# A change to a kernel

A Trainium2 kernel in Tile. Each change is traced through the code before it is run; then its result is given, and at the end why.

## The inputs

From the reference program:

~~~python
kernel_name = 'mk_conv_preact_d1_conv_nchw256_8b64b0'
def setup_inputs(seed: int = 0):
    np.random.seed(seed)
    _w = jnp.asarray
    def _rec_inputs():
        import jax
        import jax.numpy as jnp
        _gk = jax.random.key(seed)
        x = 7.22e-05 + 1 * jax.random.normal(jax.random.fold_in(_gk, 1), (32, 256, 32, 32), jnp.float32)
        return x
    x = _rec_inputs()
    def _L0_conv_setup():
        import jax, jax.numpy as jnp
        import numpy as np
        N_HEADS = 8
        EMBED_C = 256
        OUT_C = 256
        MASK_CENTER = True
        def _to_multihead(t):
            B, C, S = t.shape
            return jnp.transpose(t.reshape(B, N_HEADS, C // N_HEADS, S), (0, 1, 3, 2))
        key = jax.random.key(seed)
        ks = jax.random.split(key, 5)
        B, C, H, W = (32, 256, 32, 32)
        x = jax.random.normal(ks[0], (B, C, H, W), dtype=jnp.float32)
        s = 1.0 / np.sqrt(C)
        q_w = jax.random.normal(ks[1], (EMBED_C, C), dtype=jnp.float32) * s
        q_b = jax.random.normal(ks[2], (EMBED_C,), dtype=jnp.float32) * s
        kv_w = jax.random.normal(ks[3], (EMBED_C + OUT_C, C), dtype=jnp.float32) * s
        kv_b = jax.random.normal(ks[4], (EMBED_C + OUT_C,), dtype=jnp.float32) * s
        return {'x': x, 'q_w': q_w, 'q_b': q_b, 'kv_w': kv_w, 'kv_b': kv_b}
    _L0_conv_all = _L0_conv_setup()
    _L0_conv_in = {k: v for k, v in _L0_conv_all.items() if k in ('q_w', 'q_b', 'kv_w', 'kv_b', )}
    del _L0_conv_all
    return {
        "x": x,
        "L0_conv_q_w": _L0_conv_in["q_w"],
        "L0_conv_q_b": _L0_conv_in["q_b"],
        "L0_conv_kv_w": _L0_conv_in["kv_w"],
        "L0_conv_kv_b": _L0_conv_in["kv_b"],
    }
~~~

## The kernel

This version passes the check below. Parts that the changes do not touch are left out, as marked.

~~~python
import math
from contextlib import ExitStack
import concourse.bass as bass
import concourse.tile as tile
from concourse import mybir
from concourse.masks import make_identity
from concourse._compat import with_exitstack
F32 = mybir.dt.float32
I32 = mybir.dt.int32
AF = mybir.ActivationFunctionType
ALU = mybir.AluOpType
AX = mybir.AxisListType
ENG = mybir.EngineType
PSUM = bass.MemoryType.PSUM
P = 128
HD = 32
CPG = 8
HALF = 512
MASKED = -10000.0
LOWEST = -1.0e30
SUM_MIN = 1.0e-20
SUM_MAX = 1.0e20
HALFBANK = HALF // 2
SHORT = 3 * P
ROW = 64
KEYS = 64
@with_exitstack
def tile_norm_attention_residual(
    ctx: ExitStack,
    tc: tile.TileContext,
    x: bass.AP,
    q_w: bass.AP,
    q_b: bass.AP,
    kv_w: bass.AP,
    kv_b: bass.AP,
    out: bass.AP,
):
    nc = tc.nc
    B, C, H, W = x.shape
    S = H * W
    NG = C // P
    NB = S // P
    NH = S // HALF
    BPH = HALF // P
    SCALE = 1.0 / math.sqrt(HD)
    const = ctx.enter_context(tc.tile_pool(name="const", bufs=1))
    x_in = x.rearrange("b (g p) h w -> b p g (h w)", p=P)
    x_out = out.rearrange("b (g p) h w -> b p g (h w)", p=P)
    ident = const.tile([P, P], F32, name="ident")
    make_identity(nc, ident)
    ones = const.tile([P, 1], F32, name="ones")
    nc.gpsimd.memset(ones, 1.0)
    power = const.tile([P, NG], F32, name="power")
    nc.gpsimd.memset(power, -0.5)
    pick = const.tile([P, HD], F32, name="pick")
    nc.gpsimd.memset(pick, 1.0)
    avg = const.tile([P, P // CPG, CPG], F32, name="avg")
    nc.gpsimd.memset(avg, 1.0 / CPG)
    nc.gpsimd.affine_select(
        out=avg, in_=avg, pattern=[[-CPG, P // CPG], [0, CPG]],
        compare_op=ALU.is_ge, fill=0.0, base=0, channel_multiplier=1,
# ... lines 62 to 67 left out
    in_range = const.tile([P, ROW], F32, name="in_range")
    nc.gpsimd.memset(in_range, 1.0)
    inv_last = const.tile([P, 4, HALF // HD], F32, name="inv_last")
    place = const.tile([P, 1], mybir.dt.uint32, name="place")
    nc.gpsimd.iota(place, pattern=[[0, 1]], base=0, channel_multiplier=1)
    group_of = const.tile([P, 1], mybir.dt.uint32, name="group_of")
    nc.vector.tensor_scalar(group_of, place, 3, None, ALU.logical_shift_right)
    eps = const.tile([P, 1], F32, name="eps")
    nc.gpsimd.memset(eps, 1e-5)
    wT = const.tile([P, NG, 3 * C], F32, name="wT")
    qk_bias = const.tile([P, 2, NG], F32, name="qk_bias")
    v_bias_col = const.tile([P, NG], F32, name="v_bias_col")
    def unshifted():
        live = {}
        bank_free = [tc.alloc_semaphore(f"bank_free_{k}") for k in range(2)]
        begun = tc.alloc_semaphore("begun")
        xpool = tc.alloc_tile_pool(name="xpool", bufs=4)
        def load_part(b, g, cols):
            if (g, cols.start) == (0, 0):
                live["x", b] = xpool.tile([P, NG, S], F32, tag="x", name=f"x_{b}")
            nc.sync.dma_start(out=live["x", b][:, g, cols], in_=x_in[b, :, g, cols])
        def load(b):
            width = S if b else HALF
            for g in range(NG):
                for at in range(0, S, width):
                    load_part(b, g, slice(at, at + width))
        load(0)
        work = tc.alloc_tile_pool(name="work", bufs=2)
        qkpool = tc.alloc_tile_pool(name="qkpool", bufs=2)
        epool = tc.alloc_tile_pool(name="epool", bufs=3)
        small = tc.alloc_tile_pool(name="small", bufs=2)
        dram = tc.alloc_tile_pool(name="dram", bufs=2, space=bass.MemoryType.DRAM)
        ps_s = tc.alloc_tile_pool(name="ps_s", bufs=2, space=PSUM)
        ps_t = tc.alloc_tile_pool(name="ps_t", bufs=1, space=PSUM)
        ps_o = tc.alloc_tile_pool(name="ps_o", bufs=1, space=PSUM)
        pools = [xpool, work, qkpool, epool, small, dram, ps_s, ps_t, ps_o]
        def lone(name):
            return ps_o.tile([P, HALF], F32, tag="acc", name=name)
        def room(name):
            at = live.pop("room", None)
            if at is None:
                at = ps_s.tile([P, 2, HALF], F32, tag="sT", name=name)
                live["room"] = at
                return at[:, 0, :]
            return at[:, 1, :]
        def load_weights(junk):
            arrived = live["arrived"] = tc.alloc_semaphore("arrived")
            nc.scalar.activation(junk, live["x", 0][:, 0, HALF : HALF + 1], AF.Identity)
            nc.scalar.sem_inc(arrived, 1)
            nc.sync.wait_ge(arrived, 1)
            for n, w in enumerate((q_w, kv_w[0:C], kv_w[C : 2 * C])):
                live["wn", n] = epool.tile([P, 4, SHORT], F32, tag=f"eh{n}", bufs=1, name=f"wn_{n}")[:, :NG, :C]
                nc.sync.dma_start(out=live["wn", n], in_=w.rearrange("(o p) c -> p o c", p=P))
            nc.sync.dma_start(out=qk_bias[:, 0, :], in_=q_b.rearrange("(g p) -> p g", p=P))
            nc.sync.dma_start(out=qk_bias[:, 1, :], in_=kv_b[0:C].rearrange("(g p) -> p g", p=P))
            nc.sync.dma_start(out=v_bias_col, in_=kv_b[C : 2 * C].rearrange("(g p) -> p g", p=P))
        def turn_weights(n):
            wn = live["wn", n]
            pt = ps_s.tile([P, 2, HALF], F32, tag="sT", name=f"wt_{n}")
            for cc in range(NG):
                for o in range(NG):
                    nc.tensor.transpose(pt[:, cc, o * P : (o + 1) * P], wn[:, o, cc * P : (cc + 1) * P], ident)
            nc.scalar.copy(wT[:, :, n * C : (n + 1) * C], pt[:, :, :C])
        def keep_busy(n, width=P):
            pt = ps_s.tile([P, 2, HALF], F32, tag="sT", name="busy")
            for _ in range(n):
                nc.tensor.matmul(pt[:width, 0, :width], lhsT=ident[:, :width], rhs=ident[:, :width], start=True, stop=True)
        def product(out, lhsT, rhs, start=True, stop=True, more=1):
            for c in range(P // HD):
                part, n = slice(HD * c, HD * (c + 1)), more if c == 0 else 1
                width = rhs.shape[-1] // n
                for k in range(n):
                    cols = slice(k * width, (k + 1) * width)
                    nc.tensor.matmul(
                        out[part, cols], lhsT=lhsT[:, part], rhs=rhs[:, cols], start=start, stop=stop, skip_group_check=True
                    )
        def blocks(tokens, s, turned=False):
            of = tokens.rearrange("p (n t) -> p n t", t=P)[:, s::2, :]
            return of[:, :, ::-1] if turned else of
        def norm_channels(b, g):
            if g == 0:
                live["mv", b] = small.tile([P, NG, 2], F32, tag="mv", name=f"mv_{b}")
                live["st", b] = small.tile([P, NG, NH * 6], F32, tag="st", bufs=1, name=f"st_{b}")
            st = live["st", b][:, g, :].rearrange("p (c s) -> p c s", c=NH)
            for c in range(NH):
                nc.vector.bn_stats(st[:, c, :], live["x", b][:, g, c * HALF : (c + 1) * HALF])
            if b == 0:
                nc.vector.bn_aggr(live["mv", b][:, g, :], st)
        def norm_gather(b):
            n = NH * 6
            each = live["each", b] = dram.tile([P, NG * n], F32, tag="st", name=f"each_{b}")
            nc.sync.dma_start(out=each, in_=live.pop(("st", b)).rearrange("p g s -> p (g s)"))
        def norm_spread(b):
            n = NH * 6
            eight = small.tile([P, HALF], F32, tag="turned", bufs=1, name=f"eight_{b}")[:, : CPG * NG * n]
            live["eight", b] = eight.rearrange("p (c g s) -> p c g s", c=CPG, g=NG)
            nc.gpsimd.indirect_dma_start(
                eight, None, live["each", b].rearrange("(m c) s -> m (c s)", c=CPG),
                bass.IndirectOffsetOnAxis(ap=group_of[:, 0:1], axis=0),
            )
        def norm_groups(b):
            for g in range(NG):
                nc.vector.bn_aggr(live["mv", b][:, g, :], live["eight", b][:, :, g, :])
            mv = live["mv", b]
            live["minus_mean", b] = small.tile([P, NG], F32, tag="mean", name=f"mean_{b}")
            nc.vector.tensor_scalar(live["minus_mean", b], mv[:, :, 0], -1.0, None, ALU.mult)
            live["rstd", b] = small.tile([P, NG], F32, tag="rstd", name=f"rstd_{b}")
            nc.vector.tensor_scalar(live["rstd", b], mv[:, :, 1], 1e-5, None, ALU.add)
        def norm_mean(b):
            mv = live["mv", b]
            pm = lone(f"pm_{b}")
            product(pm[:, :NG], avg, mv[:, :, 0])
            live["dev", b] = small.tile([P, NG], F32, tag="dev", bufs=1, name=f"dev_{b}")
            nc.vector.tensor_sub(live["dev", b], mv[:, :, 0], pm[:, :NG])
            mean = small.tile([P, NG], F32, tag="mean", name=f"mean_{b}")
            nc.scalar.activation(mean, pm[:, :NG], AF.Identity, scale=-1.0)
            live["minus_mean", b] = mean
        def norm_deviation(b):
            mv, dev = live["mv", b], live["dev", b]
            nc.vector.tensor_mul(dev, dev, dev)
            nc.vector.tensor_add(dev, dev, mv[:, :, 1])
        def norm_variance(b):
            pv = lone(f"pv_{b}")
            product(pv[:, :NG], avg, live.pop(("dev", b)))
            rstd = small.tile([P, NG], F32, tag="rstd", name=f"rstd_{b}")
            live["rstd", b] = rstd
            nc.vector.tensor_scalar_add(rstd, pv[:, :NG], 1e-5)
        def norm_rstd(b):
            rstd = live["rstd", b]
            nc.gpsimd.tensor_tensor(rstd, rstd, power, ALU.pow)
            if b == 0:
                return
            live["shift", b] = small.tile([P, NG], F32, tag="shift", name=f"shift_{b}")
            nc.gpsimd.tensor_tensor(live["shift", b], live["minus_mean", b], rstd, ALU.mult)
        def norm_apply(b, hf, g, which=(0, 1)):
            if (g, which[0]) == (0, 0):
                live["xn", b, hf] = work.tile([P, NG, HALF], F32, tag="xn", bufs=2, name=f"xn_{b}_{hf}")
            xn, xt = live["xn", b, hf][:, g, :], live["x", b][:, g, hf * HALF : (hf + 1) * HALF]
            rstd = live["rstd", b][:, g : g + 1]
            for s in which:
                to, of = blocks(xn, s), blocks(xt, s, s == 1)
                if (b, hf, s) == (0, 0, 1):
                    nc.scalar.activation(to, live["less_mean"][:, g], AF.Identity, scale=rstd)
                elif b == 0:
                    nc.vector.tensor_scalar(to, of, live["minus_mean", b][:, g : g + 1], rstd, ALU.add, ALU.mult)
                else:
                    nc.scalar.activation(to, of, AF.Identity, bias=live["shift", b][:, g : g + 1], scale=rstd)
        def project_qk(b, g, n, hf, bank=room):
            key = ("qk"[n], b, g)
            if hf == 0:
                live[key] = qkpool.tile([P, S], F32, tag="qk"[n], name=f"{'qk'[n]}_{b}_{g}")
            cols = slice(hf * HALF, (hf + 1) * HALF)
            pp = bank(f"pp_{b}_{g}_{n}_{hf}")
            for cc in range(NG):
                product(
                    pp, wT[:, cc, n * C + g * P : n * C + (g + 1) * P], live["xn", b, hf][:, cc, :],
                    start=cc == 0, stop=cc == NG - 1, more=2 if (g, n, cc) == (0, 0, NG - 1) else 1,
                )
            nc.scalar.activation(
                live[key][:, cols], pp, AF.Identity, bias=qk_bias[:, n, g : g + 1], scale=(SCALE, 1.0)[n],
            )
        def project_v(b, n, bank=room):
            if n == 0:
                live["v", b] = work.tile([P, NB, C], F32, tag="v", name=f"v_{b}")
            pp = bank(f"ppv_{b}_{n}").rearrange("p (s c) -> p s c", c=C)
            hf, at = divmod(2 * n * P, HALF)
            for s in range(2):
                tokens = slice(at + s * P, at + (s + 1) * P)
                for cc in range(NG):
                    product(
                        pp[:, s, :], live["xn", b, hf][:, cc, tokens], wT[:, cc, 2 * C : 3 * C], start=cc == 0, stop=cc == NG - 1,
                    )
            nc.scalar.copy(live["v", b][:, 2 * n : 2 * n + 2, :], pp)
        def projections(b):
            def qk(n, g, hf, *bank):
                return lambda: project_qk(b, g, n, hf, *bank)
            def v(n, *bank):
                return lambda: project_v(b, n, *bank)
            early = [lone] if b == 0 else []
            return [
                qk(0, 0, 0, *early), qk(1, 0, 0), qk(0, 0, 1, *early), v(0), qk(1, 0, 1), qk(0, 1, 0, lone),
                qk(1, 1, 0), v(1), v(2), v(3), qk(0, 1, 1), qk(1, 1, 1, lone),
            ]
        def both(label, kb, first, width, at=0):
            return [(label, c, at, kb, first, width) for c in (0, KEYS)]
        def row(kb, blocks, more=()):
            return [
                ("o", 0, 0, kb + 1, (kb + 1) * P, KEYS), ("o", KEYS, 0, kb + 1, (kb + 1) * P, P),
                ("e", 0, KEYS, kb, kb * P, blocks * P),
                ("e", KEYS, P, kb, kb * P + KEYS, blocks * P - KEYS),
            ] + list(more)
        def pieces(i):
            kb, first, short, _, _ = VISITS[i]
            ops = {}
            for j in range(4):
                for label, c, at, k, q, width in short:
                    at += j * SHORT
                    while width:
# ... lines 266 to 268 left out
                        at, q, width = at + n, q + n, width - n
                for label, a, b in (("L", 0, HALF), ("La", 0, HALFBANK), ("Lb", HALFBANK, HALF)):
                    ops[j, label, None] = [(j, c, None, a, kb, first + a, b - a) for c in (0, KEYS)]
            return ops
        def program(i):
            named = pieces(i)
            order, waits = [], 0
            for word in VISITS[i][4].split():
                if word == "W":
                    order.append(waits)
                    waits += 1
                else:
                    j, label = int(word[0]), word[1:]
                    key = (j, label, None) if label[0] == "L" else (j, label[:-1], int(label[-1]))
                    order += named[key]
            raised = {}
            for n, op in enumerate(order):
                if isinstance(op, int) or op[2] is None:
                    continue
                later = [
                    m for m in range(n + 1, len(order))
                    if not isinstance(order[m], int) and order[m][2] == op[2] and order[m][0] != op[0]
                ]
# ... lines 292 to 300 left out
        def score(b, g, to, op):
            j, c, _, at, kb, first, width = op
            rows = slice(HD * j, HD * (j + 1))
            return nc.tensor.matmul(
                to[c : c + KEYS, at : at + width], lhsT=live["k", b, g][rows, kb * P + c : kb * P + c + KEYS],
                rhs=live["q", b, g][rows, first : first + width], start=True, stop=True, skip_group_check=True,
            )
        def select(to, of, odd):
            nc.gpsimd.affine_select(
                out=to, in_=of, pattern=[[0, 4], [(1, -1)[odd], P]], compare_op=ALU.is_gt, fill=0.0, base=0,
                channel_multiplier=(-1, 1)[odd],
            )
        def mask(b, g, i):
            e, eh = live["e", b, g, "L", i], live["e", b, g, "H", i]
            if i == 0:
                select(e[:, :, :P], e[:, :, :P], 0)
                nc.gpsimd.memset(e[0:1, :, 0:1], 1.0)
                select(eh[:, :, :P], eh[:, :, :P], 1)
            elif i < 4:
                square = epool.tile([P, 4, 2 * P], F32, tag="d", bufs=3, name=f"diagonal_{b}_{g}_{i}")
                live["e", b, g, "D", i] = square
                for s in range(2):
                    select(square[:, :, s * P : (s + 1) * P], eh[:, :, (1 - s) * KEYS : (3 - s) * KEYS], s)
        def scores(b, v):
            g, i = divmod(v, len(VISITS))
            name = f"{b}_{g}_{i}"
            _, _, short, sooner, _ = VISITS[i]
            order, ends, begin = PROGRAMS[i]
            wide = max(at + width for _, _, at, _, _, width in short)
            e = epool.tile([P, 4, HALF], F32, tag="e0" if i < 2 else "e", bufs=4 if i < 2 else 3, name=f"e_{name}")
            eh = epool.tile([P, 4, SHORT], F32, tag=f"eh{(b * N + v) % 3}", bufs=1, name=f"eh_{name}")
            heads = [sooner, [j for j in range(4) if j not in sooner]]
            banks = [ps_s.tile([P, 2, HALF], F32, tag="sT", name=f"sT_{name}_{a}") for a in range(2)]
            tri = ps_t.tile([P, 3 * HALF], F32, tag="tri", name=f"tri_{name}")
            long_of = {j: banks[a][:, n, :] for a in range(2) for n, j in enumerate(heads[a])}
            first, rest = [], []
            for n, op in enumerate(order):
                if isinstance(op, int):
                    live["free", op] = live.get(("free", op), 0) + list(ends.values()).count(op)
                    wait = nc.tensor.wait_ge(bank_free[op], live["free", op])
                    for ins in first:
                        tc.declare_no_dep(wait.ins, ins.ins, reason="the semaphore orders them")
                    continue
                ins = score(b, g, long_of[op[0]] if op[2] is None else tri, op)
                if n in ends:
                    ins.then_inc(bank_free[ends[n]], 1)
                if op[2] is not None:
                    if n < begin:
                        tc.no_tile_sem_insts.add(ins.ins.name)
                        first.append(ins)
                    else:
                        rest.append(ins)
            for lo in rest:
                for ins in first:
                    tc.declare_no_dep(lo.ins, ins.ins, reason="the semaphore orders them")
            for a in range(2):
                step = heads[a][1] - heads[a][0]
                nc.scalar.activation(e[:, heads[a][0] : heads[a][1] + 1 : step, :], banks[a], AF.Exp)
            if v == N - 3:
                nc.scalar.sem_inc(begun, 1)
            exp = nc.scalar.activation(
                eh[:, :, :wide], tri.rearrange("p (j q) -> p j q", q=SHORT)[:, :, :wide], AF.Exp
            )
            for ins in first:
                tc.add_to_no_dep_group(f"first_{name}", ins.ins)
                tc.add_to_no_dep_group("first", ins.ins)
            tc.declare_no_dep(exp.ins, group=f"first_{name}", reason="through the last products")
            tc.declare_fence(exp.ins, group=f"first_{name}")
            live["e", b, g, "L", i], live["e", b, g, "H", i] = e, eh
            mask(b, g, i)
        def tile_of(b, g, at):
            kind, i, cols = at
            return live["e", b, g, kind, i][:, :, cols]
        def values(b, v, part):
            g, i = divmod(v, len(VISITS))
            hf, *parts = PRODUCTS[i]
            total = sum(map(len, parts))
            for n, (at, kb, of) in enumerate(parts[part], part * len(parts[0])):
                first, last = FIRST[hf] == i and n == 0, LAST[hf] == i and n == total - 1
                if first:
                    live["acc"] = lone(f"acc_{b}_{g}_{hf}")
                acc, e = live["acc"], tile_of(b, g, at)
                for j in range(4):
                    h = 4 * g + j
                    nc.tensor.matmul(
                        acc[HD * j : HD * (j + 1), of], lhsT=live["v", b][:, kb, h * HD : (h + 1) * HD],
                        rhs=e[:, j, :], start=first, stop=last, skip_group_check=True,
                    )
            if part and LAST[hf] == i:
                if (b, g, hf) == (B - 1, NG - 1, NH - 1):
                    live["num", b, NH * g + hf] = acc
                else:
                    num = work.tile([P, HALF], F32, tag="num", bufs=8, name=f"num_{b}_{g}_{hf}")
                    nc.scalar.copy(num, acc)
                    live["num", b, NH * g + hf] = num
        def add_keys(b, v):
            g, i = divmod(v, len(VISITS))
            for to, at in ADDS[i]:
                to = tile_of(b, g, to)
                nc.vector.tensor_add(to, to, tile_of(b, g, at))
            hf = PRODUCTS[i][0]
            if LAST[hf] == i:
                live["sum", b, g, hf] = live["e", b, g, "L", hf]
        def fold(b, n, rows):
            total = live["sum", b, *divmod(n, NH)]
            if (n, rows) == (1, HD):
                nc.gpsimd.drain()
            if (n, rows) == (1, 2 * HD):
                nc.gpsimd.wait_ge(begun, b + 1)
            nc.gpsimd.dma_start(out=total[:rows], in_=total[rows : 2 * rows], accum_op=ALU.add)
        def stack(b, n):
            if n == 0:
                live["folded", b] = work.tile([P, 4, HALF], F32, tag="folded", bufs=1, name=f"folded_{b}")
            total = live.pop(("sum", b, *divmod(n, NH)))
            nc.sync.dma_start(out=live["folded", b][n * HD : (n + 1) * HD], in_=total[:HD])
        def sum_folded(b, heads):
            if heads.start == 0:
                live["rows", b] = small.tile([P, ROW], F32, tag="rows", name=f"rows_{b}")
            for j in heads:
                turned = small.tile([P, HALF], F32, tag="turned", bufs=1, name=f"turned_{b}_{j}")
                nc.vector.transpose(turned, live["folded", b][:, j, :])
                nc.vector.tensor_reduce(
                    live["rows", b][:, j * HALF // HD : (j + 1) * HALF // HD],
                    turned.rearrange("p (k r) -> p k r", r=HD), AX.X, ALU.add,
                )
        def sum_keys(pd, e, of, start=True, stop=True):
            for j in range(4):
                nc.tensor.matmul(
                    pd[HD * j : HD * (j + 1), of], lhsT=pick, rhs=e[:, j, :],
                    start=start, stop=stop, skip_group_check=True,
                )
        def sums(n, parts, more=True):
            start = ("pd", n) not in live
            if start:
                live["pd", n] = room(f"pd_{n}")
            for k, (at, of) in enumerate(parts):
                sum_keys(
                    live["pd", n], tile_of(B - 1, n // NH, at), of, start and k == 0, k == len(parts) - 1 and not more
                )
            if n == 3:
                live["den", n] = live["pd", n]
            elif not more:
                live["den", n] = small.tile([P, HALF], F32, tag="den", bufs=2, name=f"den_{n}")
                nc.scalar.copy(live["den", n], live["pd", n])
        def check(rows, least, most):
            nc.vector.scalar_tensor_tensor(in_range, rows, least, in_range, ALU.is_ge, ALU.mult)
            nc.vector.scalar_tensor_tensor(in_range, rows, most, in_range, ALU.is_le, ALU.mult)
        def invert(b):
            rows = live["rows", b]
            check(rows, SUM_MIN, SUM_MAX)
            inv = small.tile([P, ROW], F32, tag="inv", name=f"inv_{b}")
            nc.vector.reciprocal(inv, rows)
            turned = small.tile([P, ROW], F32, tag="inv_turned", name=f"inv_turned_{b}")
            nc.vector.transpose(turned, inv)
            spread = live["spread", b] = dram.tile([2, 4, 2, HALF], F32, tag="inv", name=f"inverses_{b}")
            nc.sync.dma_start(
                out=spread.rearrange("a n j (m c) -> (n j m) a c", c=HD), in_=turned.rearrange("p (a c) -> p a c", a=2),
            )
        def with_scores(ahead=0):
            v = live["visit"]
            more = [n for i in range(v + 1, v + 1 + ahead) for n in PROGRAMS[i % len(VISITS)][1].values()]
            nc.sync.wait_ge(bank_free[0], live["free", 0] + more.count(0))
        def spread_inverses(b, h):
            if h == 0:
                live["rb", b] = work.tile([P, 4, HALF], F32, tag="rb", bufs=1, name=f"rb_{b}")
            nc.sync.dma_start(
                out=live["rb", b][h * HD : (h + 1) * HD],
                in_=live["spread", b][h // 2, :, h % 2, :].unsqueeze(0).broadcast_to([HD, 4, HALF]),
            )
        def invert_here(b, n, within=slice(0, HALF)):
            if ("rb", b) not in live:
                live["rb", b] = work.tile([P, 4, HALF], F32, tag="folded", bufs=1, name="rb_last")
            k = (within.stop - within.start) // HD
            turned = small.tile([P, HALF], F32, tag="turned", bufs=1, name=f"turned_{b}_{n}_{within.start}")[:, : k * HD]
            nc.vector.transpose(turned, live["den", n][:, within])
            inv = inv_last[:, n, within.start // HD : within.stop // HD]
            nc.vector.reciprocal(inv, turned.rearrange("p (k r) -> p k r", r=HD)[:, :, 0])
            nc.vector.transpose(
                live["rb", b][:, n, within].rearrange("p (k r) -> p k r", r=HD),
                inv.unsqueeze(2).broadcast_to([P, k, HD]),
            )
        def finish(b, n, within=slice(0, HALF), later=None, queue=nc.sync):
            g, hf = divmod(n, NH)
            cols = slice(hf * HALF + within.start, hf * HALF + within.stop)
            num, rb, xt = live["num", b, n], live["rb", b][:, n, within], live["x", b]
            num = num[:, within]
            nc.vector.tensor_mul(num, num, rb)
            start, count = within.start // P, (within.stop - within.start) // P
            for s in range(min(count, 2)):
                nc.vector.scalar_tensor_tensor(
                    blocks(rb, s), blocks(num, s, (start + s) % 2 == 1), v_bias_col[:, g : g + 1],
                    blocks(xt[:, g, cols], s), ALU.add, ALU.add,
                )
            if cols.start == 0:
                nc.vector.tensor_copy(rb[:, 0:1], xt[:, g, 0:1])
            send = lambda: queue.dma_start(out=x_out[b, :, g, cols], in_=rb)
            if later is None:
                send()
            else:
                later(send)
        def end_last(b):
            both = [slice(0, HALF - P), slice(HALF - P, HALF)]
            for part in both:
                invert_here(b, 3, part)
            last = inv_last.rearrange("p n k -> p (n k)")
            bounds = [small.tile([P, ROW], F32, tag=tag, name=f"{tag}_last") for tag in ("rows", "inv")]
            nc.gpsimd.tensor_scalar(bounds[0], last, 1.0 / SUM_MAX, None, ALU.is_ge)
# ... lines 508 to 511 left out
            count = const.tile([1, 1], F32, name="count")
            nc.scalar.activation(pc[0:1, :ROW], pc[0:1, :ROW], AF.Identity, accum_out=count)
            inside = const.tile([1, 1], I32, name="inside")
            nc.scalar.copy(inside, count)
            for part in both:
                finish(b, 3, part, queue=nc.sync if part.start == 0 else nc.scalar)
            return inside
        Q = lambda a, b: slice(int(a * P), int(b * P))
        WHOLE = "1s0 2s1 3s2 0L 2L 1L 3L W 0s0 1s1 W 2s2"
        VISITS = [
# ... lines 522 to 533 left out
        N = NG * len(VISITS)
        PROGRAMS = [program(i) for i in range(len(VISITS))]
        PRODUCTS = [
# ... lines 537 to 554 left out
        FIRST, LAST = (0, 2), (1, 4)
        ADDS = [
# ... lines 557 to 562 left out
            [
                (("L", 1, Q(3, 4)), ("H", 3, Q(1.5, 2.5))), (("L", 1, Q(3.5, 4)), ("H", 3, Q(2.5, 3))),
                (("L", 1, Q(0, 4)), ("L", 3, Q(0, 4))), (("L", 1, Q(0, 2)), ("D", 2, Q(0, 2))),
            ],
            [
                (("L", 1, Q(1, 4)), ("H", 4, Q(0, 3))), (("L", 1, Q(0, 4)), ("L", 4, Q(0, 4))),
                (("L", 1, Q(2, 4)), ("D", 3, Q(0, 2))),
            ],
        ]
        WHOLE_OF = [(("L", n % NH, Q(0, 4)), Q(0, 4)) for n in range(NG * NH)]
        FIRST_ROWS = [(("H", 0, Q(0, 3)), Q(1, 4)), (("D", 1, Q(0, 2)), Q(2, 4)), (("H", 1, Q(1.5, 2.5)), Q(3, 4))]
        SECOND = [(("L", 2, Q(0, 4)), Q(0, 4)), (("H", 2, Q(1.5, 3)), Q(2, 3.5))]
        THIRD = [
            (("L", 3, Q(0, 4)), Q(0, 4)), (("D", 2, Q(0, 2)), Q(0, 2)),
            (("H", 3, Q(1.5, 2.5)), Q(3, 4)), (("H", 3, Q(2.5, 3)), Q(3.5, 4)),
        ]
        FOURTH = [(("D", 3, Q(0, 2)), Q(2, 4)), (("L", 4, Q(0, 4)), Q(0, 4)), (("H", 4, Q(0, 3)), Q(1, 4))]
        at, after = {}, {}
        def when(i, f, where=at):
            where.setdefault(i, []).append(f)
        def prepare(b, whens):
            for n, f in zip(whens, [
                lambda: norm_channels(b, 0), lambda: norm_channels(b, 1), lambda: norm_gather(b), lambda: norm_spread(b),
                lambda: norm_groups(b), lambda: norm_rstd(b),
            ] + [lambda hf=hf, g=g: norm_apply(b, hf, g) for hf, g in ((0, 0), (0, 1), (1, 0))]
              + [lambda s=s: norm_apply(b, 1, 1, (s,)) for s in range(2)]):
                if n is None:
                    f()
                elif isinstance(n, tuple):
                    n[1].setdefault(n[0], []).insert(0, f)
                else:
                    when(n, f, after)
        PROJECT = (-5, -4, -2, -3, 0, 1, 1, -1, 2, 4, 3, 6)
        PREPARE = (-12, -11, -10, -10, -9, -8, -7, -6, -4, -4, -3)
        SUMS = (4, 6, 8, 11)
        STACK = (6, 9, 11, 14)
        LOAD = 5
        SPREAD = (1, 1, 3, 4)
        FINISH = (N + 11, N + 11, N + 12, N + 13)
        every = range(4)
        ALIGN = 52, 0, 16
        with tc.manual_schedule(engines={ENG.PE, ENG.Activation, ENG.DVE, ENG.Pool, ENG.SP}):
            junk = small.tile([P, 1], F32, tag="most", name="junk")
            nc.scalar.activation(junk, ones, AF.Exp)
            load_weights(junk)
            for _ in range(ALIGN[0]):
                nc.vector.drain()
            for _ in range(ALIGN[1]):
                nc.gpsimd.wait_ge(live["arrived"], 1)
            keep_busy(56, HD)
            for g in range(NG):
                norm_channels(0, g)
            norm_mean(0)
            keep_busy(6, HD)
            odd = work.tile([P, 4, HALF], F32, tag="folded", bufs=1, name="less_mean")[:, 0, :]
            live["less_mean"] = odd.rearrange("p (g n t) -> p g n t", g=NG, t=P)
            for g in range(NG):
                nc.scalar.activation(
                    live["less_mean"][:, g], blocks(live["x", 0][:, g, :HALF], 1, True), AF.Identity,
                    bias=live["minus_mean", 0][:, g : g + 1],
                )
            if B > 1:
                nc.scalar.sem_inc(live["arrived"], 1)
                nc.sync.wait_ge(live["arrived"], 2)
                load(1)
            for _ in range(ALIGN[2]):
                nc.sync.drain()
            norm_deviation(0)
            norm_variance(0)
            turn_weights(0)
            norm_rstd(0)
            for hf in range(NH):
                for g in range(NG):
                    norm_apply(0, hf, g)
                if hf == 0:
                    turn_weights(1)
                    keep_busy(1)
                    turn_weights(2)
                    nc.vector.tensor_scalar_mul(qk_bias[:, 0, :], qk_bias[:, 0, :], SCALE)
            units = projections(0)
            for n, f in zip((None, None, 0, None, 0, 1, 1, 1) + PROJECT[8:], units):
                if n is None:
                    f()
                else:
                    when(n, f)
            if B > 1:
                prepare(1, (None, None, None, None, 1, 2, 3, 4, 6, 6, 7))
            for b in range(B):
                first, last = b * N, b == B - 1
                if b >= 1:
                    for n, f in zip(PROJECT, projections(b)):
                        when(first + n, f)
                if b >= 2:
                    for n in range(NG * NH):
                        cols = slice(n % NH * HALF, (n % NH + 1) * HALF)
                        v = max(first - 2 * N + LOAD, 0)
                        if n % NH == 0:
                            when(v, lambda n=n: with_scores(n // NH))
                        when(v, lambda b=b, n=n, cols=cols: load_part(b, n // NH, cols))
                    prepare(b, [
                        (first + n, after) if k == 1 else first + n for k, n in enumerate(PREPARE)
                    ])
                if not last:
                    for n in every:
                        v = first + SUMS[n]
                        when(v, lambda b=b, n=n: fold(b, n, 2 * HD), at if n == 0 else after)
                        when(v + 1, lambda b=b, n=n: fold(b, n, HD), after)
                        when(first + STACK[n], lambda b=b, n=n: stack(b, n), at if n else after)
                    late = b == B - 2
                    v = first + N + (4 if late else 5)
                    when(v, lambda b=b: sum_folded(b, every[:2]), after)
                    when(v + 1, lambda b=b: sum_folded(b, every[2:]), after)
                    when(v + 2, lambda b=b: invert(b))
                    for n in every:
                        at_visit = v + 2 + (0 if late else SPREAD[n])
                        if not late and n > 1:
                            when(at_visit, with_scores)
                        when(at_visit, lambda b=b, n=n: spread_inverses(b, n))
                    for n in every:
                        v = first + (N + 8 + n // 2 if late else FINISH[n])
                        later = None if late else lambda send, first=first, v=v, n=n: when(*((first + 2 * N + 3, send) if n < 2 else (v + 1, send, after)))
                        when(v, lambda b=b, n=n, later=later: finish(b, n, later=later), after)
                else:
                    when(first + 4, lambda: sums(0, WHOLE_OF[:1], False), after)
                    when(first + 5, lambda: sums(1, WHOLE_OF[1:2] + THIRD + FOURTH, False), after)
                    when(first + 7, lambda: sums(2, WHOLE_OF[2:3] + FIRST_ROWS, False), after)
                    for n, v in enumerate((6, 7, 8)):
                        when(first + v, lambda b=b, n=n: invert_here(b, n), after)
                        when(first + v, lambda b=b, n=n: finish(b, n), after)
            for i in range(B * N + 1):
                live["visit"] = i
                live.pop("room", None)
                if i < B * N:
                    scores(*divmod(i, N))
                b, v = divmod(i - 1, N)
                if i == B * N:
                    sums(3, FOURTH, False)
                if i:
                    values(b, v, 0)
                for f in at.pop(i, ()):
                    f()
                if i:
                    values(b, v, 1)
                    if b < B - 1 or v < 3:
                        add_keys(b, v)
                if i == B * N - 1:
                    sums(3, WHOLE_OF[3:] + SECOND + THIRD)
                for f in after.pop(i, ()):
                    f()
            assert not at and not after
            inside = end_last(B - 1)
        for p in reversed(pools):
            p.release()
        for ins in nc.cur_bb.bb.instructions:
            if "TilePoolBoundary op=release" in ins.concise():
                tc.declare_no_dep(ins, group="first", reason="exponentials behind them are waited for")
        return inside
    def shifted():
        with ExitStack() as inner:
            pool = inner.enter_context(tc.tile_pool(name="g_pool", bufs=1))
            ps = inner.enter_context(tc.tile_pool(name="g_ps", bufs=1, space=PSUM))
            v_bias = pool.tile([P, C], F32, name="v_bias")
            nc.sync.dma_start(out=v_bias, in_=kv_b[C : 2 * C].rearrange("(o c) -> o c", o=1).broadcast_to([P, C]))
            masked_bias = pool.tile([P, 1], F32, name="masked_bias")
            nc.gpsimd.memset(masked_bias, MASKED)
            hidden_i = pool.tile([P, NB], I32, name="hidden_i")
            nc.gpsimd.iota(hidden_i, pattern=[[-P, NB]], base=S, channel_multiplier=-1)
            hidden = pool.tile([P, NB], F32, name="hidden")
            nc.gpsimd.tensor_copy(hidden, hidden_i)
            mask = pool.tile([P, 2 * S], F32, name="mask")
# ... lines 733 to 737 left out
            head_rows = pool.tile([P, 4], F32, name="head_rows")
# ... lines 739 to 747 left out
            head_cols = pool.tile([P, 4 * P], F32, name="head_cols")
# ... lines 749 to 751 left out
            with tc.For_i(0, B, 1) as b:
                xt = pool.tile([P, NG, S], F32, name="g_x")
                nc.sync.dma_start(out=xt, in_=x_in[bass.ds(b, 1)].rearrange("o p g s -> p (o g) s"))
                mv = pool.tile([P, NG, 2], F32, name="g_mv")
                for g in range(NG):
                    st = pool.tile([P, NH, 6], F32, name="g_st")
                    for c in range(NH):
                        nc.vector.bn_stats(st[:, c, :], xt[:, g, c * HALF : (c + 1) * HALF])
                    nc.vector.bn_aggr(mv[:, g, :], st)
                pp = ps.tile([P, HALF], F32, name="g_pp")
                nc.tensor.matmul(pp[:, :NG], lhsT=avg, rhs=mv[:, :, 0], start=True, stop=True)
                mean = pool.tile([P, NG], F32, name="g_mean")
                nc.scalar.activation(mean, pp[:, :NG], AF.Identity, scale=-1.0)
                dev = pool.tile([P, NG], F32, name="g_dev")
                nc.gpsimd.tensor_tensor(dev, mv[:, :, 0], mean, ALU.add)
                nc.gpsimd.tensor_tensor(dev, dev, dev, ALU.mult)
                nc.gpsimd.tensor_tensor(dev, dev, mv[:, :, 1], ALU.add)
                nc.tensor.matmul(pp[:, :NG], lhsT=avg, rhs=dev, start=True, stop=True)
                rstd = pool.tile([P, NG], F32, name="g_rstd")
                nc.scalar.activation(rstd, pp[:, :NG], AF.Identity, bias=eps)
                nc.gpsimd.tensor_tensor(rstd, rstd, power, ALU.pow)
                xn = pool.tile([P, NG, S], F32, name="g_xn")
                for g in range(NG):
                    nc.vector.tensor_scalar(
                        xn[:, g, :], xt[:, g, :], mean[:, g : g + 1], rstd[:, g : g + 1], ALU.add, ALU.mult
                    )
                v = pool.tile([P, NB * C], F32, name="g_v")
                still = pool.tile([P, NG, P], F32, name="g_still")
# ... lines 780 to 786 left out
                y = pool.tile([P, NG * S], F32, name="g_y")
                nc.gpsimd.tensor_copy(y, xt.rearrange("p g s -> p (g s)"))
                with tc.For_i(0, NG, 1) as g:
                    qk = pool.tile([P, 2 * S], F32, name="g_qk")
                    for n in range(2):
                        nc.gpsimd.tensor_copy(still, wT[:, :, bass.ds(n * C + g * P, P)])
                        for hf in range(NH):
                            for cc in range(NG):
                                nc.tensor.matmul(
# ... lines 796 to 802 left out
                    vg = pool.tile([P, NB, P], F32, name="g_vg")
                    nc.gpsimd.tensor_copy(vg, v.rearrange("p (k c) -> p k c", c=C)[:, :, bass.ds(g * P, P)])
                    with tc.For_i(0, NB, 1) as i, tc.For_i(0, 4, 1) as j:
                        qj = pool.tile([P, P], F32, name="g_qj")
                        nc.scalar.activation(qj, qk[:, bass.ds(i * P, P)], AF.Identity, scale=head_rows[:, bass.ds(j, 1)])
                        sc = ps.tile([P, S], F32, name="g_sc")
                        for hf in range(NH):
                            nc.tensor.matmul(
                                sc[:, hf * HALF : (hf + 1) * HALF], lhsT=qj,
                                rhs=qk[:, S + hf * HALF : S + (hf + 1) * HALF], start=True, stop=True,
                            )
                        e = pool.tile([P, S], F32, name="g_e")
                        nc.vector.tensor_add(e, sc, mask[:, bass.ds(S - i * P, S)])
                        shift = pool.tile([P, 1], F32, name="g_shift")
                        nc.vector.tensor_reduce(shift, e, AX.X, ALU.max)
                        nc.vector.tensor_scalar(shift, shift, -1.0, -MASKED, ALU.mult, ALU.min)
                        rest = pool.tile([P, 1], F32, name="g_rest")
                        nc.scalar.activation(rest, shift, AF.Exp, bias=masked_bias)
                        nc.gpsimd.tensor_tensor(rest, rest, hidden[:, bass.ds(i, 1)], ALU.mult)
                        total = pool.tile([P, 1], F32, name="g_total")
                        nc.scalar.activation(e, e, AF.Exp, bias=shift, accum_out=total)
                        nc.gpsimd.tensor_tensor(total, total, rest, ALU.add)
                        nc.vector.reciprocal(total, total)
                        nc.scalar.activation(e, e, AF.Identity, scale=total)
                        vj = pool.tile([P, NB, P], F32, name="g_vj")
                        nc.gpsimd.tensor_tensor(
                            vj, vg, head_cols[:, bass.ds(j * P, P)].unsqueeze(1).broadcast_to([P, NB, P]), ALU.mult
                        )
                        pt = ps.tile([P, S], F32, name="g_pt")
                        for k in range(NB):
                            nc.tensor.transpose(pt[:, k * P : (k + 1) * P], e[:, k * P : (k + 1) * P], ident)
                        eT = pool.tile([P, S], F32, name="g_eT")
                        nc.scalar.copy(eT, pt)
                        acc = ps.tile([P, P], F32, name="g_acc")
# ... lines 837 to 841 left out
                        nc.vector.tensor_add(y[:, cols], y[:, cols], acc)
                nc.sync.dma_start(
                    out=x_out[bass.ds(b, 1)].rearrange("o p g s -> p (o g) s"), in_=y.rearrange("p (g s) -> p g s", g=NG)
                )
    inside = unshifted()
    ALL = 3 * P * ROW
# ... lines 848 to 852 left out
_INS = ["x", "L0_conv_q_w", "L0_conv_q_b", "L0_conv_kv_w", "L0_conv_kv_b"]
def kernel(**inputs):
# ... lines 855 to 861 left out
    for name in _INS:
        a = _np.ascontiguousarray(inputs[name])
        arrays[f"in_{name}_dram"] = a
        args.append(nc.dram_tensor(f"in_{name}_dram", a.shape, _mybir.dt.from_np(a.dtype), kind="ExternalInput").ap())
    shape = inputs["x"].shape
    args.append(nc.dram_tensor("out_0_dram", shape, _mybir.dt.float32, kind="ExternalOutput").ap())
# ... lines 868 to 872 left out
~~~

## The check

Each version is built for the chip and then run in the instruction-level simulator with its race detector on. The run must end, and the outputs must be finite and agree with the reference within bounds. A version can fail by a data race, a semaphore race, a deadlock, NaN or inf, wrong values, a read of memory that it has not written, or a refusal by the build. The simulator fills memory that was never written with NaN and refuses most reads of bytes that still belong to an earlier tile. Tile gives a tile its slot at its first write; tiles of one tag take their slots in the order in which the code first writes them, while other ready work may be reordered; a deadlock over slots is found when the kernel is built.

## Change 1, to the kernel above

~~~diff
--- before.py
+++ after.py
@@ -23,6 +23,7 @@
 HALFBANK = HALF // 2
 SHORT = 3 * P
 ROW = 64
+TURN = 16
 KEYS = 64
 @with_exitstack
 def tile_norm_attention_residual(
@@ -410,19 +411,22 @@
             nc.gpsimd.dma_start(out=total[:rows], in_=total[rows : 2 * rows], accum_op=ALU.add)
         def stack(b, n):
             if n == 0:
-                live["folded", b] = work.tile([P, 4, HALF], F32, tag="folded", bufs=1, name=f"folded_{b}")
+                live["folded", b] = work.tile([P, 4, HALFBANK], F32, tag="stacked", bufs=1, name=f"folded_{b}")
             total = live.pop(("sum", b, *divmod(n, NH)))
-            nc.sync.dma_start(out=live["folded", b][n * HD : (n + 1) * HD], in_=total[:HD])
+            for s in range(2):
+                at = n * HD + s * TURN
+                nc.sync.dma_start(
+                    out=live["folded", b][at : at + TURN], in_=total[:TURN, :, s * HALFBANK : (s + 1) * HALFBANK]
+                )
         def sum_folded(b, heads):
             if heads.start == 0:
                 live["rows", b] = small.tile([P, ROW], F32, tag="rows", name=f"rows_{b}")
-            for j in heads:
-                turned = small.tile([P, HALF], F32, tag="turned", bufs=1, name=f"turned_{b}_{j}")
-                nc.vector.transpose(turned, live["folded", b][:, j, :])
-                nc.vector.tensor_reduce(
-                    live["rows", b][:, j * HALF // HD : (j + 1) * HALF // HD],
-                    turned.rearrange("p (k r) -> p k r", r=HD), AX.X, ALU.add,
-                )
+            turned = small.tile([P, HALF], F32, tag="turned", bufs=1, name=f"turned_{b}_{heads.start}")
+            nc.vector.transpose(turned, live["folded", b][:, heads.start : heads.stop, :].rearrange("p j q -> p (j q)"))
+            nc.vector.tensor_reduce(
+                live["rows", b].rearrange("p (j s k) -> p j k s", s=2, k=HALFBANK // HD)[:, heads.start : heads.stop],
+                turned.rearrange("p (j k s r) -> p j k s r", j=len(heads), s=2, r=TURN), AX.X, ALU.add,
+            )
         def sum_keys(pd, e, of, start=True, stop=True):
             for j in range(4):
                 nc.tensor.matmul(
@@ -469,7 +473,7 @@
             )
         def invert_here(b, n, within=slice(0, HALF)):
             if ("rb", b) not in live:
-                live["rb", b] = work.tile([P, 4, HALF], F32, tag="folded", bufs=1, name="rb_last")
+                live["rb", b] = xpool.tile([P, NG, S], F32, tag="x", name="rb_last").rearrange("p g (hf q) -> p (g hf) q", hf=NH)
             k = (within.stop - within.start) // HD
             turned = small.tile([P, HALF], F32, tag="turned", bufs=1, name=f"turned_{b}_{n}_{within.start}")[:, : k * HD]
             nc.vector.transpose(turned, live["den", n][:, within])
@@ -595,7 +599,7 @@
         PROJECT = (-5, -4, -2, -3, 0, 1, 1, -1, 2, 4, 3, 6)
         PREPARE = (-12, -11, -10, -10, -9, -8, -7, -6, -4, -4, -3)
         SUMS = (4, 6, 8, 11)
-        STACK = (6, 9, 11, 14)
+        STACK = (7, 10, 12, 15)
         LOAD = 5
         SPREAD = (1, 1, 3, 4)
         FINISH = (N + 11, N + 11, N + 12, N + 13)
@@ -614,7 +618,7 @@
                 norm_channels(0, g)
             norm_mean(0)
             keep_busy(6, HD)
-            odd = work.tile([P, 4, HALF], F32, tag="folded", bufs=1, name="less_mean")[:, 0, :]
+            odd = work.tile([P, 4, HALFBANK], F32, tag="stacked", bufs=1, name="less_mean").rearrange("p j q -> p (j q)")[:, :HALF]
             live["less_mean"] = odd.rearrange("p (g n t) -> p g n t", g=NG, t=P)
             for g in range(NG):
                 nc.scalar.activation(
@@ -667,7 +671,8 @@
                         v = first + SUMS[n]
                         when(v, lambda b=b, n=n: fold(b, n, 2 * HD), at if n == 0 else after)
                         when(v + 1, lambda b=b, n=n: fold(b, n, HD), after)
-                        when(first + STACK[n], lambda b=b, n=n: stack(b, n), at if n else after)
+                        when(v + 2, lambda b=b, n=n: fold(b, n, TURN), after)
+                        when(first + STACK[n], lambda b=b, n=n: stack(b, n), after)
                     late = b == B - 2
                     v = first + N + (4 if late else 5)
                     when(v, lambda b=b: sum_folded(b, every[:2]), after)
~~~

### Trace

1. The hunks, in order.
 - `TURN = 16`: a new constant.
 - `stack`: tile `folded_b` shrinks to `[P, 4, HALFBANK]` (4096 B per partition) and moves to tag `stacked`, bufs 1. Two SP DMAs per `n` write partitions `n*32 + s*16 .. +16`.
 - `sum_folded`: one transpose and one reduce per call over two heads. It writes `rows` through a `p j k s` view.
 - `invert_here`: `rb_last` moves from tag `folded` to `xpool` tag `x` (bufs 4), viewed as `[P, 4, 512]`.
 - `STACK`: (6, 9, 11, 14) becomes (7, 10, 12, 15).
 - `less_mean`: moves to tag `stacked`, with the first 512 of 1024 columns used.
 - Schedule: a third `fold(b, n, TURN)` is added at `v + 2`, and every `stack` call goes to `after`.

2. Value layout. After `fold(.., TURN)`, `total[:16]` holds the sum of all 128 rows. `stack` puts column half s at partition `n*32 + s*16 + r`, so `folded[32n+16s+r, j, q]` is query 256s+q. The transpose works on 32×32 blocks. `turned[32n+c, (j k)*32 + 16s + r]` is therefore `folded[32n+16s+r, j, 32k+c]`. The view `p (j k s r)` has 2·8·2·16 = 512 elements, and the reduction over r leaves (j, k, s). The old column was j*16 + query//32 = j*16 + 8s + k. The new output view `p (j s k) -> p j k s` with k = 8 writes exactly that column, and 4·2·8 = 64 = `ROW`. `invert` is unchanged and correct for this layout.

3. Operand legality. The reduce input has four free dims (j, k, s, r) and the output three. The Trainium skill's SBUF page describes an operand as a start address with step/count pairs in a 4-D layout plus a separate channel count, so four free dims fit. The transpose input merges two contiguous heads, since j steps 256 and q runs 256. Each stack DMA keeps partitions in dim 0. `heads` is `range(0,2)` or `range(2,4)`, so `.start`, `.stop` and `len` all exist.

4. Folds and pops. `stack` pops `("sum", ...)`; does any fold come after its stack? With `SUMS` (4, 6, 8, 11) the third folds fall at 6, 8, 10, 13 and the stacks at 7, 10, 12, 15. All folds precede. Each fold reads rows that the previous one wrote, and the accumulate is a DMA issued from gpsimd, as the Trainium skill's DMA page requires. Tile orders the overlap of rows `[:32]`, then `[16:32]` into `[:16]`, with semaphores.

5. The number of visits. `VISITS` is partly left out. `LAST = (1, 4)`, the last `ADDS` entry uses `("L", 4, ...)` and `mask` tests `i < 4`, so the visits printed are 0..4 and N = 2·5 = 10. `SUMS` agrees. `add_keys` for visit 1 runs at 2 (fold at 4), for 4 at 5 (fold at 6), for 6 at 7 (fold at 8), and for 9 at 10 (fold at 11).

6. The `e0` slots (bufs 4). `L` tiles are written at visits 0, 1, 5, 6, and the next batch writes the same slots at 10, 11, 15, 16. The stacks that read them last are emitted at 7, 10, 12, 15, each before the reuse. Can SP hold `stack(3)` behind something that needs the reused tile? At visit 15, before `stack(3)`, SP does `with_scores(1)`, which waits for visit 16's increments. Those come from score matmuls that need the exponentials of visit 15, not those of 16. No cycle appears in the printed lines.

7. `rb_last` in `xpool`. With B = 32 it is the 33rd tile of tag `x` and follows x_28. x_28 is last read by `finish(28)` at visits 280 + 21..23, at most 303. `rb_last` is first written by `invert_here` at 310 + 6 = 316. The slot is free long before. `(g hf)` indexes n = NH*g + hf, matching `live["rb", b][:, n, within]`. Every column is written by the last transpose of `invert_here` before `finish` reads it.

8. The `stacked` slot between batches. `folded_b` is first written at first+7 `after`. The previous batch's second `sum_folded` is at first−10+16 = first+6. `less_mean` is long read by then, and its 512 columns fit in 1024. Memory falls: 8192 B becomes 4096 B, and no new tile slot is added in `xpool`.

9. Readers of `folded` against the new stack visits. The reader's schedule is untouched:
 `late = b == B - 2`, `v = first + N + (4 if late else 5)`, `when(v, lambda b=b: sum_folded(b, every[:2]), after)`.
 For b = 0 and b = 15, v = first+15. `stack(3)` is also at first+15 `after`, and the loop over `every` registers it before `sum_folded`. Both run in that order, so the writes come first.

10. The late batch, b = 30. Here first = 300 and v = 300 + 10 + 4 = 314. `sum_folded(30, range(0, 2))` runs in `after[314]`. `stack(30, 3)` now runs at 300 + 15 = 315, `after`. Before the change it was at 314 in `at`, ahead of the sum. Does the reader avoid the fourth stack's partitions? `live["folded", b][:, heads.start : heads.stop, :]` takes all 128 partitions, while `stack(30, 3)` is the only writer of 96..127 (n*HD = 96, then 112). At visit 314 only `stack` 0, 1, 2 have been emitted, at 307, 310 and 312, covering partitions 0..95.

11. Could Tile or the manual schedule put the DMA first? The read is traced before the write, so the only dependency Tile can form between them is that `stack(30, 3)` waits for the transpose. The transpose waits for earlier writers only. Thus on every schedule it reads 32 partitions × 512 columns that `folded_30` has never written. The slot has bufs 1 and was held by `folded_29`, so those bytes still belong to the earlier tile. The check refuses such a read.

12. The second call, `sum_folded(30, range(2, 4))` at 315, comes after `stack(30, 3)` in the same list and is sound. If the stale read were allowed, the sums of group 1, second half, heads 0 and 1 would be batch 29's, finite but wrong. The simulator's refusal is met before any comparison of outputs.

13. Weighing. The layout, the slots of `e0`, `x` and `stacked`, and the added folds close. `STACK[3]` moved to 15 while the late batch's sum stayed at N+4 = 14, so the read precedes its only writer on every schedule. The forecast is a read of bytes of `folded_30` that still hold the earlier tile's data, met in batch 30. The left-out lines (`VISITS`) matter only through N, which step 5 fixes by the printed indices.

Verdict before the run: it reads memory that it has not written, or goes out of bounds (chance of passing: 4 in 100).

### Result

The version read memory that it had not written, or went out of bounds.

~~~text
RuntimeError: Attempt to read data for sbuf tensor folded_30_27010 (id: 1602) accessed memory that's potentially conflicting with
  - folded_29_26150 (line 414, id: 1552)
~~~

## Trying a fix

Steps 10 and 11 found it: `folded_30` is read at visit 314, and the bytes still owned by `folded_29` are those `stack(30, 3)` fills at 315. `STACK[3]` became 15 under a late offset of 4. The sum must follow that stack; moving it keeps the stacks' new spacing.

~~~diff
--- before.py
+++ after.py
@@ -675,5 +675,5 @@
                         when(first + STACK[n], lambda b=b, n=n: stack(b, n), after)
                     late = b == B - 2
-                    v = first + N + (4 if late else 5)
+                    v = first + N + 5
                     when(v, lambda b=b: sum_folded(b, every[:2]), after)
                     when(v + 1, lambda b=b: sum_folded(b, every[2:]), after)
~~~

Batch 30 now sums at 315 and 316; `stack(30, 3)` is registered earlier in the list of 315, so all 128 partitions are written first. `invert` and the spreads fall at 317, still before `finish` at 318 and 319. The `turned` slot is now shared with `invert_here(31, 0)` at 316, where the sum comes first. `rb_29` is last sent at 314. The remaining risk is a tail fault that the stopped run hid. Chance of passing: 88 in 100.

The patched version passed the check.

The run confirms that batch 30's sums at 315 and 316 meet filled rows and that no further fault shows in the simulator; the patched version was not run on a chip. The patch cures the fault. It gives up one visit between the late batch's inversion, now at 317, and its first `finish` at 318.

## Why change 1 failed

The deciding rule, that bytes of an earlier tile may not be read, comes from the check; the order comes from the code. Before the change the fourth stack stood in `at`, which runs before `after` of the same visit. The values would be wrong on a chip too (not run): a write traced after the read cannot supply it, so heads 0 and 1 of group 1's second half would be divided by batch 29's sums.

The trace in hindsight. Step 10 decided it, by comparing the visits of the late batch's sum and its fourth stack; step 11 showed that no schedule can put the write first. Step 5 rests on an inference, since `VISITS` is left out: five visits were read off `LAST`, `ADDS` and `mask`. The message agrees with it. The pass of the patched version, which leaves the rest of the change alone, settles in the simulator the doubts closed in steps 2, 3, 6 and 7: the new layout, the reduce's four free dims, the `e0` slots and `rb_last` in `xpool`.

To carry over. When a producer's visit is moved later in a hand-written schedule, recompute every consumer's visit in each branch, the late batch included, and compare list (`at` or `after`) and registration order where the visits tie.
